# A change to a kernel

A Trainium2 kernel in raw Bass. Each change is traced through the code before it is run; then its result is given, and at the end why.

## The inputs

From the reference program:

~~~python
kernel_name = 'mk_xattn_ffn_d2_seqx_r4_788ec7'
~~~

The reference program's inputs, by name, type and shape:

~~~text
x: float32 [32, 128, 512]
ctx_2048: float32 [32, 128, 512]
L0_xattn_w: float32 [512]
L0_xattn_u: float32 [512]
L0_ffn_Wa: float32 [512, 1536]
L0_ffn_Wp: float32 [512, 512]
L0_ffn_w_std: float32 [16]
L0_ffn_w_rec: float32 [16]
L1_xattn_Wi: float32 [1536, 16]
L1_xattn_bi: float32 [16]
L1_xattn_Wf: float32 [1536, 16]
L1_xattn_bf: float32 [16]
L1_xattn_ln_scale: float32 [512]
L1_ffn_gate_w: float32 [512, 32]
L1_ffn_w_gate: float32 [32, 512, 192]
L1_ffn_w_up: float32 [32, 512, 192]
L1_ffn_w_down: float32 [32, 192, 512]
~~~

## The kernel

This version passes the check below. Parts that the changes do not touch are left out, as marked.

~~~python
from contextlib import ExitStack
import concourse.bass as bass
from concourse import mybir
F32 = mybir.dt.float32
BF16 = mybir.dt.bfloat16
F16 = mybir.dt.float16
U32 = mybir.dt.uint32
ALU = mybir.AluOpType
ACT = mybir.ActivationFunctionType
AX = mybir.AxisListType
P = 128
NEG = -1.0e30
K_SHIFT = 16.0
ROUND = 1.5 * 2.0 ** 23
U_CAP = 70.0
def build(nc, x, ctx_in, w, u, Wa, Wp, w_std, w_rec, Wi, bi, Wf, bf, ln_scale, gate_w, w_gate, w_up,
          w_down, out, NB=None, NE=None):
    B, T, D = x.shape
    H = w_std.shape[0]
    R = 8
    DH = D // H
    DS = DH - R
    KC = D // P
    E = gate_w.shape[1]
    INTER = w_gate.shape[2]
    I2 = INTER - P
    CAP = 2 * (B * T * 8 // E)
    assert T == P and H == 16 and DH == 32 and KC == 4 and E == 32 and INTER == 192
    nb, ne = NB or B, NE or E
    THRESH = 0.1
    QSCALE = float(DH) ** -0.5
    TOK = B * T
    GROUP = 2 * P
    SLOTS = E * CAP
    COLS = SLOTS // P
    WSC = 256.0
    acc_d = nc.dram_tensor("acc_scratch", [TOK + 3 * GROUP, D], F32, kind="Internal").ap()
    z_d = nc.dram_tensor("z_scratch", [TOK + GROUP, D], F32, kind="Internal").ap()
    slot_d = nc.dram_tensor("slot_scratch", [SLOTS + P, 2], U32, kind="Internal").ap()
    with ExitStack() as whole:
        def sem(name):
            return whole.enter_context(nc.semaphore(name))
        def sbw(name, shape, dt=F32):
            return whole.enter_context(nc.sbuf_tensor(name, shape, dt))
        ps = whole.enter_context(nc.psum_tensor("ps", [P, 8, 512], F32))
        counts = sbw("counts", [P, E], U32)
        with ExitStack() as ctx:
            def sb(name, shape, dt=F32):
                return ctx.enter_context(nc.sbuf_tensor(name, shape, dt))
# ... lines 50 to 289 left out
            KT_BANK = 0
            CT_BANK = 7
            YT_BANK = 3
            XN_BANK = 3
            Q_BANK = 5
            K_BANK = 0
            V_BANK = 1
            S_BANK = 4
            NM_BANK = 2
            SUM_BANK = 2
            O_BANK = 4
            PR_BANK = 4
            QT_BANK = 3
            G_BANK = 0
            RT_BANK = 3
            LT_BANK = 0
            LD_BANK = 4
            QK_BANK = 0
            VC_BANK = 1
            HT_BANK = 2
            EN_BANK = 5
            HB_BANK = 2
            ZT_BANK = 1
            R_BANK = 6
            EN_COL = 0
# ... lines 315 to 354 left out
                def load_x(i):
                    sp.wait_ge(x_free, 1)
                    sp.sem_inc(x_free, -1)
                    sp.dma_start(xt[:, :], x[bass.ds(i, 1)].rearrange("a p d -> p (a d)")).then_inc(x_loaded, 16)
                def load_ctx(i):
                    sp.wait_ge(ct_free, 1)
                    sp.sem_inc(ct_free, -1)
                    sp.dma_start(ct[:, :], ctx_in[bass.ds(i, 1)].rearrange("a p d -> p (a d)")).then_inc(ctx_loaded, 16)
                def store(i):
                    sp.wait_ge(x3_go, 1)
                    sp.sem_inc(x3_go, -1)
                    sp.dma_start(acc_d[bass.ds(i * P, P), :], x3[:, :]).then_inc(x3_stored, 16)
# ... lines 367 to 381 left out
            def _(pool):
# ... lines 383 to 412 left out
                def done(a):
                    a.then_inc(pool_step, 1)
                    pool.wait_ge(pool_step, 1)
                    pool.sem_inc(pool_step, -1)
                def put(t, value, base, pattern):
                    done(pool.affine_select(out=t, in_=t, compare_op=ALU.not_equal, fill=value, base=base, pattern=pattern,
                                            channel_multiplier=1))
# ... lines 420 to 460 left out
                def weigh_gg():
                    pool.wait_ge(e_ready, 1)
                    pool.sem_inc(e_ready, -1)
                    pool.tensor_tensor(gg[:, :, :], gam[:, :, :], ex[:, :, :], ALU.mult).then_inc(g_ready, 1)
                def weigh_cc():
                    pool.tensor_tensor(cc[:, :, :], zc[:, :, :], ex[:, :, :], ALU.mult).then_inc(cc_ready, 1)
                def add_past_weights():
                    pool.wait_ge(past_ready, 1)
                    pool.sem_inc(past_ready, -1)
                    pool.wait_ge(ctx_used, 1)
                    pool.sem_inc(ctx_used, -1)
                    pool.tensor_tensor(cc[:, :, 1:T], cc[:, :, 1:T], sq_[:, :, 0:T - 1], ALU.add).then_inc(den_ready, 1)
                def hold_ctx():
                    pool.tensor_copy(vTk[:, :, :], vT[:, :, :]).then_inc(pool_step, 1)
                    pool.wait_ge(pool_step, 1)
                    pool.sem_inc(pool_step, -1)
                    pool.sem_inc(vT_free, 1)
                def spread_ctx():
                    pool.wait_ge(kT2_free, 1)
                    pool.sem_inc(kT2_free, -1)
                    pool.tensor_copy(kT2[:, :, :], vTk[:, :, :]).then_inc(pool_step, 1)
                    pool.wait_ge(pool_step, 1)
                    pool.sem_inc(pool_step, -1)
                    pool.sem_inc(kT2_ready, 1)
# ... lines 485 to 493 left out
                def make_keys():
                    pool.wait_ge(pos_ready, 1)
                    pool.sem_inc(pos_ready, -1)
                    pool.tensor_scalar(kept[:, :], pos[:, :], float(CAP), None, ALU.is_lt)
                    pool.tensor_scalar(key3[:, :], pos[:, :], 0.5 - P / 2, 1.0 / P, ALU.add, ALU.mult)
                    pool.tensor_scalar(key2[:, :], pos[:, :], float(COLS), None, ALU.mult).then_inc(pool_step, 1)
                    pool.wait_ge(pool_step, 1)
                    pool.sem_inc(pool_step, -1)
                    pool.tensor_scalar(key3[:, :], key3[:, :], ROUND, None, ALU.add)
                    pool.tensor_tensor(kept[:, :], kept[:, :], sel[:, :], ALU.mult)
                    pool.tensor_tensor(key2[:, :], key2[:, :], slot1[:, :], ALU.add).then_inc(pool_step, 1)
# ... lines 505 to 513 left out
                def make_pairs():
# ... lines 515 to 520 left out
                    pool.sem_inc(pool_step, -1)
                    pool.tensor_scalar(miss[:, :], miss[:, :], -1.0, None, ALU.add)
                    pool.tensor_scalar(tok_f[:, :], tok_f[:, :], float(T), None, ALU.add).then_inc(pool_step, 1)
                    pool.wait_ge(pool_step, 1)
                    pool.sem_inc(pool_step, -1)
# ... lines 526 to 531 left out
                def store_pairs():
                    for k in range(8):
                        pool.indirect_dma_start(out=slot_d[:, :], out_offset=bass.IndirectOffsetOnAxis(ap=slots[:, k:k + 1], axis=0),
                                                in_=pair[:, k, :], in_offset=None).then_inc(pairs_stored, 16)
                pool.wait_ge(tabs_ready, 1)
                pool.sem_inc(tabs_ready, -1)
                pool.wait_ge(scratch_set, 80)
                pool.sem_inc(scratch_set, -80)
                def pairs_done(n):
                    pool.wait_ge(pairs_stored, n * (16 * 8))
# ... lines 542 to 575 left out
            def _(act):
# ... lines 577 to 592 left out
                def rstd_of(n, eps):
                    act.wait_ge((st0, st1, st2, st3)[n], 1)
                    act.sem_inc((st0, st1, st2, st3)[n], -1)
                    act.activation(lnv[n][:, :], mv[n][:, 1:2], ACT.Ln, bias=eps[:, :]).then_inc(act_step, 1)
                    act.wait_ge(act_step, 1)
                    act.sem_inc(act_step, -1)
                    act.activation(rstd[n][:, :], lnv[n][:, :], ACT.Exp, scale=-0.5).then_inc((rs0, rs1, rs2, rs3)[n], 1)
                def exp_k():
                    act.wait_ge(kT_ps, 1)
                    act.sem_inc(kT_ps, -1)
                    act.activation(ex[:, :, :].rearrange("p k t -> p (k t)"), ps[:, KT_BANK, :], ACT.Exp,
                                   bias=nshift[:, :]).then_inc(e_ready, 1)
                def vT_copy():
                    act.wait_ge(cT_ps, 1)
                    act.sem_inc(cT_ps, -1)
                    act.sem_inc(ct_free, 1)
                    act.wait_ge(vT_free, 1)
                    act.sem_inc(vT_free, -1)
                    act.activation(vT[:, :, :].rearrange("p k t -> p (k t)"), ps[:, CT_BANK, :], ACT.Copy).then_inc(vT_ready, 1)
                def xnT_copy():
                    act.wait_ge(xnT_ps, 1)
                    act.sem_inc(xnT_ps, -1)
                    act.activation(xnT[:, :, :].rearrange("p k t -> p (k t)"), ps[:, XN_BANK, :], ACT.Copy).then_inc(xnT_ready, 1)
                def q_copy():
                    act.wait_ge(q_ps, 1)
                    act.sem_inc(q_ps, -1)
                    act.activation(qs[:, :, :].rearrange("p k t -> p (k t)"), ps[:, Q_BANK, :], ACT.Copy)
                def k_copy():
                    act.wait_ge(k_ps, 1)
                    act.sem_inc(k_ps, -1)
                    act.activation(ks[:, :, :].rearrange("p k t -> p (k t)"), ps[:, K_BANK, :], ACT.Copy).then_inc(qk_ready, 1)
                def v_copy():
                    act.wait_ge(v_ps, 1)
                    act.sem_inc(v_ps, -1)
                    act.activation(vs[:, :], ps[:, V_BANK, :], ACT.Copy)
                def nmT_copy():
                    act.wait_ge(nmT_ps, 1)
                    act.sem_inc(nmT_ps, -1)
                    act.activation(nmT[:, :], ps[:, NM_BANK, 0:T], ACT.Copy).then_inc(nmT_ready, 1)
                def exps(r):
                    return act.activation(pT[:, r, :, :].rearrange("p c t -> p (c t)"), ps[:, S_BANK + r, :], ACT.Exp)
                def row_sum_inverse():
                    act.wait_ge(sum_ps, 1)
# ... lines 636 to 641 left out
                def qT_copy():
                    act.wait_ge(qT_ps, 1)
                    act.sem_inc(qT_ps, -1)
                    act.activation(qT[:, :, :].rearrange("p k t -> p (k t)"), ps[:, QT_BANK, :], ACT.Copy).then_inc(qT_ready, 1)
# ... lines 646 to 659 left out
                def efm_part():
                    act.wait_ge(fm_ready, 1)
                    act.sem_inc(fm_ready, -1)
                    act.activation(efm[:, :], fm[:, :], ACT.Exp, scale=-1.0).then_inc(efm_ready, 1)
                def rt_copy():
                    act.wait_ge(rt_ps, 1)
                    act.sem_inc(rt_ps, -1)
                    act.activation(Rt[:, :, :].rearrange("p c t -> p (c t)"), ps[:, RT_BANK, :], ACT.Copy).then_inc(spread_ready, 1)
                def lt_copy():
                    act.wait_ge(lt_ps, 1)
                    act.sem_inc(lt_ps, -1)
                    act.activation(Lt[:, :], ps[:, LT_BANK, 0:T], ACT.Copy)
                def exp_log_d(r):
                    return act.activation(dm[:, r, :, :].rearrange("p c t -> p (c t)"), ps[:, LD_BANK + r, :], ACT.Exp)
                def centred_copy():
                    act.wait_ge(vc_ps, 1)
                    act.sem_inc(vc_ps, -1)
                    act.activation(vc[:, :, 0:DH - 1], ps[:, VC_BANK, :].rearrange("p (h d) -> p h d", h=H)[:, :, 0:DH - 1],
                                   ACT.Copy).then_inc(vc_ready, 1)
                def hT_copy():
                    act.wait_ge(hT_ps, 1)
                    act.sem_inc(hT_ps, -1)
                    act.activation(hT[:, :, :].rearrange("p c t -> p (c t)"), ps[:, HT_BANK, :], ACT.Copy).then_inc(hT_ready, 1)
                def raw_heads():
                    return ps[:, HB_BANK:HB_BANK + 2, 0:8 * (DH + 1)].rearrange("p b (h e) -> p b h e", e=DH + 1)
                def head_squares():
                    act.wait_ge(raw_ps, 1)
# ... lines 687 to 692 left out
                def head_rstd():
                    act.wait_ge(hvar_ready, 1)
                    act.sem_inc(hvar_ready, -1)
                    act.activation(hlv[:, :], hvar2[:, :], ACT.Ln).then_inc(act_step, 1)
                    act.wait_ge(act_step, 1)
                    act.sem_inc(act_step, -1)
                    act.activation(hrs[:, :], hlv[:, :], ACT.Exp, scale=-0.5).then_inc(hrs_ready, 1)
                def zT_copy(i):
                    act.wait_ge(zT_ps, 1)
                    act.sem_inc(zT_ps, -1)
                    act.activation(zT[:, :, :].rearrange("p k t -> p (k t)"), ps[:, ZT_BANK, :], ACT.Copy).then_inc(zT_ready, 1)
                    act.dma_start(z_d[bass.ds(i * P, P), :], zn[:, :]).then_inc(zn_stored, 16)
                def router_exp():
                    act.wait_ge(nmx_ready, 1)
                    act.sem_inc(nmx_ready, -1)
                    act.activation(er[:, :], ps[:, R_BANK, 0:E], ACT.Exp, bias=nmx[:, :]).then_inc(er_ready, 1)
                def x1_copy():
                    act.wait_ge(x1_go, 1)
                    act.sem_inc(x1_go, -1)
                    act.activation(x1[:, :], x1n[:, :], ACT.Copy).then_inc(x1_ready, 1)
# ... lines 713 to 776 left out
            def _(pe):
                pe.wait_ge(const_ready, 1)
                pe.sem_inc(const_ready, -1)
                def turn(bank, src, signal):
                    for c in range(4):
                        m = pe.transpose(ps[:, bank, c * P:(c + 1) * P], src(c), ident[:, :])
                    m.then_inc(signal, 1)
                def k_turn():
                    pe.wait_ge(kn_ready, 1)
                    pe.sem_inc(kn_ready, -1)
                    turn(KT_BANK, lambda c: kn[:, c * P:(c + 1) * P], kT_ps)
                def ctx_turn():
                    pe.wait_ge(ctx_loaded, 16)
                    pe.sem_inc(ctx_loaded, -16)
                    turn(CT_BANK, lambda c: ct[:, c * P:(c + 1) * P], cT_ps)
                def y_turn():
                    pe.wait_ge(y_ready, 1)
                    pe.sem_inc(y_ready, -1)
                    turn(YT_BANK, lambda c: yy[:, c, :], yT_ps)
                def xn_turn():
                    pe.wait_ge(xn_ready, 1)
                    pe.sem_inc(xn_ready, -1)
                    turn(XN_BANK, lambda c: xn[:, c * P:(c + 1) * P], xnT_ps)
                def head_product(j, bank, signal):
                    for c in range(4):
                        for k in range(KC):
                            m = pe.matmul(ps[:, bank, c * T:(c + 1) * T],
                                          wqk[:, k, j, 4 * c:4 * c + 4, :].rearrange("p h d -> p (h d)"),
                                          xnT[:, k, :], start=(k == 0), stop=(k == KC - 1))
                    m.then_inc(signal, 1)
                def q():
                    head_product(0, Q_BANK, q_ps)
                def k():
                    head_product(1, K_BANK, k_ps)
                def v():
                    for k in range(KC):
                        m = pe.matmul(ps[:, V_BANK, :], xnT[:, k, :], wv[:, k, :], start=(k == 0), stop=(k == KC - 1))
                    m.then_inc(v_ps, 1)
                def masks(bank, mask):
                    for r in range(4):
                        pe.matmul(ps[:, bank + r, :], identb[:, :], mask[:, :, :].rearrange("p a t -> p (a t)"),
                                  start=True, stop=False, skip_group_check=True)
# ... lines 819 to 827 left out
                def max_turn():
                    pe.wait_ge(nm_ready, 1)
                    pe.sem_inc(nm_ready, -1)
                    pe.transpose(ps[:, NM_BANK, 0:T], nm[:, :], ident[:, :]).then_inc(nmT_ps, 1)
                def scores_turned():
                    masks(S_BANK, mask_st)
                    for c in range(4):
                        for r in range(4):
                            pe.matmul(ps[:, S_BANK + r, c * T:(c + 1) * T], ks[32 * r:32 * r + 32, c, :],
                                      qs[32 * r:32 * r + 32, c, :], start=False, stop=False, skip_group_check=True)
                def minus_max():
                    for c in range(4):
                        for r in range(4):
                            m = pe.matmul(ps[:, S_BANK + r, c * T:(c + 1) * T], pick[32 * r:32 * r + 32, c, :],
                                          nmT[32 * r:32 * r + 32, :], start=False, stop=True, skip_group_check=True)
                    m.then_inc(st_ps, 1)
                def row_sums():
                    for r in range(4):
                        m = pe.matmul(ps[32 * r:32 * r + 32, SUM_BANK, :], onesf[:, 0:DH],
                                      pT[:, r, :, :].rearrange("p c t -> p (c t)"), start=True, stop=True)
                    m.then_inc(sum_ps, 1)
# ... lines 849 to 855 left out
                def project():
                    pe.wait_ge(oT_ready, 1)
                    pe.sem_inc(oT_ready, -1)
                    for k in range(KC):
                        m = pe.matmul(ps[:, PR_BANK, :], oT[:, k, :], wp[:, k, :], start=(k == 0), stop=(k == KC - 1))
                    m.then_inc(att_ps, 1)
                def query_turn():
                    pe.wait_ge(qn_ready, 1)
                    pe.sem_inc(qn_ready, -1)
                    turn(QT_BANK, lambda c: qn[:, c * P:(c + 1) * P], qT_ps)
                def gates():
                    for j in range(2):
                        for k in range(KC):
                            m = pe.matmul(ps[0:48, G_BANK, 0:T], wg[:, j, k, :], (qT, kT2)[j][:, k, :],
                                          start=(j == 0 and k == 0), stop=(j == 1 and k == KC - 1))
                    m.then_inc(g_ps, 1)
                def spread_sums():
                    for c in range(4):
                        m = pe.matmul(ps[:, RT_BANK, c * T:(c + 1) * T], sel_r[:, c, :], nx17[:, :], start=True, stop=True)
                    m.then_inc(rt_ps, 1)
                def spread_gates():
                    pe.matmul(ps[:, LT_BANK, 0:T], sel_l[:, :], a17[:, :], start=True, stop=True).then_inc(lt_ps, 1)
# ... lines 878 to 884 left out
                def qk():
                    for c in range(4):
                        for r in range(4):
                            m = pe.matmul(ps[:, QK_BANK + r, c * T:(c + 1) * T], kT2[32 * r:32 * r + 32, c, :],
                                          qT[32 * r:32 * r + 32, c, :], start=True, stop=True)
                    m.then_inc(qk_ps, 1)
                def centre():
                    for c in range(4):
                        m = pe.matmul(ps[:, VC_BANK, c * P:(c + 1) * P], kT2[:, c, :], cmat[:, :], start=True, stop=True)
                    m.then_inc(vc_ps, 1)
                def head_sums():
                    for c in range(4):
                        for r in range(4):
                            m = pe.matmul(ps[32 * r:32 * r + 32, HT_BANK, c * T:(c + 1) * T], vc[:, 4 * c + r, :],
                                          cm[:, r, c, :], start=True, stop=True)
                    m.then_inc(hT_ps, 1)
                def max_back():
                    pe.wait_ge(efm_ready, 1)
                    pe.sem_inc(efm_ready, -1)
                    pe.transpose(ps[:, EN_BANK, EN_COL:EN_COL + H], efm[:, :], ident[0:H, 0:H])
# ... lines 905 to 912 left out
                def z_turn():
                    pe.wait_ge(zn_ready, 1)
                    pe.sem_inc(zn_ready, -1)
                    turn(ZT_BANK, lambda c: zn[:, c * P:(c + 1) * P], zT_ps)
                def router():
                    pe.wait_ge(zT_ready, 1)
                    pe.sem_inc(zT_ready, -1)
                    for k in range(KC):
                        m = pe.matmul(ps[:, R_BANK, 0:E], zT[:, k, :], gw[:, k, :], start=(k == 0), stop=(k == KC - 1))
                    m.then_inc(rl_ps, 1)
                def places():
                    pe.wait_ge(sel_ready, 1)
                    pe.sem_inc(sel_ready, -1)
                    pe.matmul(ps[:, R_BANK, 64:64 + E], ustrict[:, :], selb[:, :], start=True, stop=False)
                    pe.matmul(ps[:, R_BANK, 64:64 + E], onesb[:, :], selacc[:, :], start=False, stop=True).then_inc(pos_ps, 1)
# ... lines 928 to 1028 left out
            def _(dve):
# ... lines 1030 to 1032 left out
                dve.sem_inc(small_loaded, -64)
                dve.tensor_scalar(wpos[:, :], wch[:, :], 0.0, None, ALU.max).then_inc(dve_step, 1)
                dve.wait_ge(dve_step, 1)
                dve.sem_inc(dve_step, -1)
                dve.tensor_scalar(nwpos[:, :], wch[:, :], 0.0, -1.0, ALU.max, ALU.mult)
                dve.tensor_scalar(wneg[:, :], wch[:, :], 0.0, None, ALU.min).then_inc(dve_step, 1)
                dve.wait_ge(dve_step, 1)
                dve.sem_inc(dve_step, -1)
# ... lines 1041 to 1043 left out
                for k in range(KC):
                    dve.tensor_scalar(zc[:, k, :], steps[:, :], nwpos[:, k:k + 1], uw[:, k:k + 1], ALU.mult, ALU.add).then_inc(dve_step, 1)
                    dve.wait_ge(dve_step, 1)
                    dve.sem_inc(dve_step, -1)
                dve.tensor_scalar(zc[:, :, :], zc[:, :, :], U_CAP, None, ALU.min).then_inc(dve_step, 1)
                dve.wait_ge(dve_step, 1)
                dve.sem_inc(dve_step, -1)
                dve.sem_inc(tab_parts, 1)
                dve.tensor_scalar(hs_[:, 2, :], hs_[:, 1, :], THRESH, None, ALU.is_gt).then_inc(dve_step, 1)
                dve.wait_ge(dve_step, 1)
                dve.sem_inc(dve_step, -1)
                dve.tensor_scalar(hs_[:, 0:2, :], hs_[:, 0:2, :], 1e-8, None, ALU.max).then_inc(dve_step, 1)
                dve.wait_ge(dve_step, 1)
                dve.sem_inc(dve_step, -1)
# ... lines 1058 to 1060 left out
                for k in range(KC):
                    dve.tensor_scalar(dtab[:, k, :], onesf[:, :], decay[:, k:k + 1], None, ALU.mult).then_inc(dve_step, 1)
                    dve.wait_ge(dve_step, 1)
                    dve.sem_inc(dve_step, -1)
# ... lines 1065 to 1071 left out
                def stats(n, src):
                    dve.bn_stats(st[n][:, :], src).then_inc(dve_step, 1)
                    dve.wait_ge(dve_step, 1)
                    dve.sem_inc(dve_step, -1)
                    dve.bn_aggr(mv[n][:, :], st[n][:, :]).then_inc((st0, st1, st2, st3)[n], 1)
                def norm(n, src, dst, signal):
                    dve.wait_ge((rs0, rs1, rs2, rs3)[n], 1)
                    dve.sem_inc((rs0, rs1, rs2, rs3)[n], -1)
                    dve.tensor_scalar(dst, src, mv[n][:, 0:1], rstd[n][:, 0:1], ALU.subtract, ALU.mult).then_inc(signal, 1)
                def flat(t):
                    return t[:, :, :].rearrange("p k t -> p (k t)")
                def key_stats():
                    dve.wait_ge(x_loaded, 16)
                    dve.sem_inc(x_loaded, -16)
                    stats(0, xt[:, :])
                def key_norm():
                    norm(0, xt[:, :], kn[:, :], kn_ready)
                def past_weights():
                    dve.wait_ge(g_ready, 1)
                    dve.sem_inc(g_ready, -1)
                    dve.tensor_tensor_scan(flat(sq_), flat(dtab), flat(gg), 0.0, ALU.mult, ALU.add).then_inc(past_ready, 1)
# ... lines 1093 to 1099 left out
                def past_ctx():
                    dve.wait_ge(gv_ready, 1)
                    dve.sem_inc(gv_ready, -1)
                    dve.tensor_tensor_scan(flat(sp_), flat(dtab), flat(gv), 0.0, ALU.mult, ALU.add).then_inc(dve_step, 1)
                    dve.wait_ge(dve_step, 1)
                    dve.sem_inc(dve_step, -1)
                def add_past_ctx():
                    dve.tensor_tensor(cv[:, :, 1:T], cv[:, :, 1:T], sp_[:, :, 0:T - 1], ALU.add).then_inc(dve_step, 1)
                    dve.wait_ge(dve_step, 1)
                    dve.sem_inc(dve_step, -1)
                def wkv_inverse():
                    dve.wait_ge(den_ready, 1)
                    dve.sem_inc(den_ready, -1)
                    dve.reciprocal(rden[:, :, :], cc[:, :, :]).then_inc(dve_step, 1)
                    dve.wait_ge(dve_step, 1)
                    dve.sem_inc(dve_step, -1)
                def wkv_ratio():
                    dve.tensor_tensor(yy[:, :, :], cv[:, :, :], rden[:, :, :], ALU.mult).then_inc(y_ready, 1)
# ... lines 1118 to 1126 left out
                def row_max():
                    dve.wait_ge(s_ps, 1)
                    dve.sem_inc(s_ps, -1)
                    dve.tensor_reduce(nm[:, :].rearrange("p (r j) -> p r j", r=4)[:, :, 0:4],
                                      ps[:, S_BANK:S_BANK + 4, :].rearrange("p r (c t) -> p r c t", c=4), AX.X, ALU.max,
                                      negate=True).then_inc(nm_ready, 1)
                def divide_by_row_sums():
                    dve.wait_ge(o_ps, 1)
                    dve.sem_inc(o_ps, -1)
                    dve.wait_ge(rinv_ready, 1)
                    dve.sem_inc(rinv_ready, -1)
                    dve.tensor_tensor(flat(oT), ps[:, O_BANK, :], rinv[:, :], ALU.mult).then_inc(oT_ready, 1)
                def x2_free():
                    dve.wait_ge(x3_ready, 1)
                    dve.sem_inc(x3_ready, -1)
                    dve.sem_inc(x3_go, 1)
# ... lines 1143 to 1150 left out
                def gate_sums():
# ... lines 1152 to 1164 left out
                    dve.sem_inc(dve_step, -1)
                    dve.tensor_scalar(nx17[0:H, :], cmx[:, :], -1.0, None, ALU.mult).then_inc(m_ready, 1)
                    dve.tensor_tensor(fm[:, :], cum[:, :], cmx[:, :], ALU.add).then_inc(dve_step, 1)
                    dve.wait_ge(dve_step, 1)
                    dve.sem_inc(dve_step, -1)
                    dve.tensor_scalar(fm[:, :], fm[:, :], -50.0, None, ALU.max).then_inc(fm_ready, 1)
                def decayed_scores(r):
                    return dve.scalar_tensor_tensor(cm[:, r, :, :].rearrange("p c t -> p (c t)"), ps[:, QK_BANK + r, :], QSCALE,
                                                    dm[:, r, :, :].rearrange("p c t -> p (c t)"), ALU.mult, ALU.mult)
                def wide(t, n):
                    return t[:, :].unsqueeze(2).to_broadcast([P, H, n])
                def normalizer():
                    dve.wait_ge(nabs_ready, 1)
# ... lines 1178 to 1198 left out
                def third_stats():
                    stats(3, x3[:, :])
                def third_norm():
                    dve.wait_ge(zn_stored, 16)
                    dve.sem_inc(zn_stored, -16)
                    norm(3, x3[:, :], zn[:, :], zn_ready)
                def router_max():
                    dve.wait_ge(rl_ps, 1)
                    dve.sem_inc(rl_ps, -1)
                    dve.tensor_reduce(nmx[:, :], ps[:, R_BANK, 0:E], AX.X, ALU.max, negate=True).then_inc(nmx_ready, 1)
                def choose():
# ... lines 1210 to 1216 left out
                    dve.sem_inc(dve_step, -1)
                    dve.tensor_scalar(sel[:, :], er2[:, :], 0.0, None, ALU.is_lt)
                    dve.tensor_scalar(selb[:, :], er2[:, :], 0.0, None, ALU.is_lt).then_inc(sel_ready, 1)
                def take_places():
                    dve.wait_ge(pos_ps, 1)
                    dve.sem_inc(pos_ps, -1)
                    dve.tensor_copy(pos[:, :], ps[:, R_BANK, 64:64 + E]).then_inc(pos_ready, 1)
                    dve.tensor_tensor(selacc[:, :], selacc[:, :], selb[:, :], ALU.add)
# ... lines 1225 to 1321 left out
                for k in range(KC):
# ... lines 1323 to 1339 left out
                    dve.sem_inc(dve_step, -1)
                    dve.tensor_scalar(wqk[:, k, 0, :, :], wqk[:, k, 0, :, :], QSCALE, None, ALU.mult).then_inc(dve_step, 1)
                    dve.wait_ge(dve_step, 1)
                    dve.sem_inc(dve_step, -1)
# ... lines 1344 to 1371 left out
        with ExitStack() as ctx:
            def sb(name, shape, dt=F32):
                return ctx.enter_context(nc.sbuf_tensor(name, shape, dt))
            NGRP = CAP // GROUP
            USUAL = NGRP // 2 + 1
            YBUF = 3
# ... lines 1378 to 1383 left out
            dh = sb("dh", [P, 2, 2, D], F16)
            dl = sb("dl", [P, 2, 2, D], F16)
            slot_t = sb("slot_t", [P, COLS, 2], U32)
            rows_now = sb("rows_now", [P, 2], U32)
            wts_now = sb("wts_now", [P, 2])
            m_add = sb("m_add", [P, YBUF, 2], U32)
            xg = [sb(f"xg{b}", [P, 2, D]) for b in range(USUAL)]
            xh = sb("xh", [P, KC, GROUP], F16)
            xl = sb("xl", [P, KC, GROUP], F16)
            s1 = sb("s1", [P, GROUP])
            s2 = sb("s2", [I2, GROUP])
            h1 = sb("h1", [P, GROUP])
            h2 = sb("h2", [I2, GROUP])
            hh1 = sb("hh1", [P, GROUP], F16)
            hx2 = sb("hx2", [P, GROUP], F16)
            hl1 = sb("hl1", [P, GROUP], F16)
            y = sb("y", [P, YBUF, 2, D])
            w_loaded = sem("w_loaded")
            w_staged = sem("w_staged")
            hi_ready = sem("hi_ready")
            hi_down_ready = sem("hi_down_ready")
            slots_loaded = sem("slots_loaded")
            wh_ready0 = sem("wh_ready0")
            wh_ready1 = sem("wh_ready1")
            landed = [sem(f"rows_landed{b}") for b in range(USUAL)]
            rows_free = [sem(f"rows_free{b}") for b in range(USUAL)]
            rows_ps_act = sem("rows_ps_act")
            rows_ps_dve = sem("rows_ps_dve")
            xh_low_k = sem("xh_low_k")
            xh_low_k_pe = sem("xh_low_k_pe")
            xh_high_k_pe = sem("xh_high_k_pe")
            xl_ready = sem("xl_ready")
            gate2_ps = sem("gate2_ps")
            gate_ps = sem("gate_ps")
            up_ps = sem("up_ps")
            s2_ready = sem("s2_ready")
            s_ready = sem("s_ready")
            hx2_ready = sem("hx2_ready")
            hh1_ready = sem("hh1_ready")
            hl1_ready = sem("hl1_ready")
            y_ps = sem("y_ps")
            wy_ready = [sem(f"wy_ready{h}") for h in range(2)]
            added = [[sem(f"added{k}_{h}") for h in range(2)] for k in range(YBUF)]
            copied = sem("copied")
            id_ready = sem("id_ready")
            slots_ready = sem("slots_ready")
            all_added = sem("all_added")
            wh_ready = (wh_ready0, wh_ready1)
            block2 = ctx.enter_context(nc.Block())
            PARTS = ((0, 2 * P, 0, P), (2 * P, 2 * INTER, P, INTER))
            def in_parts(t, j, c0, c1):
                return t[:, j, :, c0:c1].rearrange("p k (s n) -> p k s n", s=2)
            def pairs_of_experts(eng, expert):
                with nc.Fori(0, ne // 2 - 1, engines=[eng.engine], hint_back_edge=True) as i:
                    for j in range(2):
                        expert(2 * i + j, j, True)
                for j in range(2):
                    expert(ne - 2 + j, j, j == 0)
            def count_of(eng, e):
                return eng.value_load(counts[0:1, bass.ds(e, 1)], min_val=1, max_val=CAP)
            def y_buffer(g):
                return YBUF - 1 if g == 0 else g % 2
            def written_out_groups(eng, n, group):
                for g in range(2, USUAL):
                    with eng.If(n > g * GROUP):
                        group(g, g)
                with eng.If(n > USUAL * GROUP):
                    group(USUAL, 2)
                    with eng.Fori(USUAL + 1, NGRP) as g:
                        with eng.If(n > g * GROUP):
                            group(g, 3)
            @block2.sync
            def _(sp):
                def load(e):
                    for n, src in enumerate((w_gate, w_up)):
                        sp.dma_start(wst[:, :, n, :], src[bass.ds(e, 1)].rearrange("a (k p) n -> p (a k) n", p=P)).then_inc(w_loaded, 16)
                    v_ = w_down[bass.ds(e, 1)].rearrange("a i d -> (a i) d")
                    sp.dma_start(wdst[:, 0, :], v_[0:P, :]).then_inc(w_loaded, 16)
                    sp.dma_start(wdst[0:I2, 1, :], v_[P:INTER, :]).then_inc(w_loaded, 16)
                sp.dma_start(slot_t[:, :, :], slot_d[0:SLOTS, :].rearrange("(p s) c -> p s c", p=P)).then_inc(slots_loaded, 16)
                load(0)
                with sp.Fori(1, ne) as e:
                    sp.wait_ge(w_staged, 1)
                    sp.sem_inc(w_staged, -1)
                    load(e)
                sp.wait_ge(w_staged, 1)
                sp.sem_inc(w_staged, -1)
                sp.wait_ge(all_added, 1)
                sp.sem_inc(all_added, -1)
                sp.dma_start(out.rearrange("b t d -> (b t) d"), acc_d[0:TOK, :]).then_inc(copied, 16)
                sp.wait_ge(copied, 16)
            @block2.gpsimd
            def _(pool):
                def gather(b, rows):
                    pool.wait_ge(rows_free[b], 1)
                    pool.sem_inc(rows_free[b], -1)
                    for h in range(2):
                        pool.indirect_dma_start(out=xg[b][:, h, :], out_offset=None, in_=z_d[:, :],
                                                in_offset=bass.IndirectOffsetOnAxis(ap=rows(h), axis=0)).then_inc(landed[b], 16)
                n_added = [pool.alloc_register(f"n_scattered{k}") for k in range(YBUF)]
                for k in range(YBUF):
                    pool.reg_mov(n_added[k], 0)
                def scatter(k, h):
                    pool.indirect_dma_start(out=acc_d[:, :], out_offset=bass.IndirectOffsetOnAxis(ap=m_add[:, k, h:h + 1], axis=0),
                                            in_=y[:, k, h, :], in_offset=None, compute_op=ALU.add).then_inc(added[k][h], 16)
                def add_rows(k):
                    pool.reg_add(n_added[k], n_added[k], 16)
                    for h in range(2):
                        pool.wait_ge(wy_ready[h], 1)
                        pool.sem_inc(wy_ready[h], -1)
                        scatter(k, h)
                def first_scatter(k):
                    pool.reg_add(n_added[k], n_added[k], 16)
                    for h in range(2):
                        scatter(k, h)
                def earlier_experts_added():
                    n_ = [pool.snap(n_added[k], min_val=16, max_val=16 * (E * NGRP + 2)) for k in range(YBUF)]
                    for k in range(YBUF):
                        for h in range(2):
                            pool.wait_ge(added[k][h], n_[k])
                def gather_group(e, g, b):
                    col = e * (CAP // P) + 2 * g
                    gather(b, lambda h: slot_t[:, col + h, 0:1])
                def expert(e):
                    n = pool.value_load(counts[0:1, e:e + 1], min_val=1, max_val=CAP)
                    with pool.If(n > 2 * GROUP):
                        gather_group(e, 2, 2)
                    add_rows(y_buffer(0))
                    with pool.If(n > 3 * GROUP):
                        gather_group(e, 3, 3)
                    earlier_experts_added()
                    add_rows(y_buffer(1))
                    if e + 1 < ne:
                        gather_group(e + 1, 0, 0)
                    with pool.If(n > 2 * GROUP):
                        with pool.If(n > 4 * GROUP):
                            gather_group(e, 4, 4)
                        add_rows(y_buffer(2))
                    if e + 1 < ne:
                        gather_group(e + 1, 1, 1)
                    with pool.If(n > 3 * GROUP):
                        with pool.If(n > USUAL * GROUP):
                            gather_group(e, USUAL, 2)
                        add_rows(y_buffer(3))
                    for g in range(4, USUAL + 1):
                        with pool.If(n > g * GROUP):
                            add_rows(y_buffer(g))
                    for g in range(USUAL + 1, NGRP):
                        with pool.If(n > g * GROUP):
                            gather_group(e, g, 3)
                            add_rows(y_buffer(g))
                pool.memset(zero_i[:, :], 0.0)
                for t_ in (hh1, hx2, hl1):
                    pool.memset(t_[:, :], 0.0)
                pool.memset(dh[:, 1, :, :], 0.0)
                pool.memset(dl[:, 1, :, :], 0.0)
                pool.memset(y[:, :, :, :], 0.0)
                pool.memset(wts_now[:, :], 0.0)
                for n, t_ in enumerate((rows_now[:, :], m_add[:, 0, :], m_add[:, 1, :], m_add[:, 2, :])):
                    pool.iota(t_.bitcast(mybir.dt.int32), pattern=[[P, 2]], base=TOK + n % 3 * GROUP, channel_multiplier=1).then_inc(pool_step, 1)
                    pool.wait_ge(pool_step, 1)
                    pool.sem_inc(pool_step, -1)
                pool.affine_select(out=ident[:, :], in_=zero_i[:, :], compare_op=ALU.not_equal, fill=1.0, base=0,
                                   pattern=[[-1, P]], channel_multiplier=1).then_inc(pool_step, 1)
                pool.wait_ge(pool_step, 1)
                pool.sem_inc(pool_step, -1)
                pool.sem_inc(id_ready, 2)
                for b in range(USUAL):
                    pool.sem_inc(rows_free[b], 1)
                first_scatter(y_buffer(0))
                pool.wait_ge(slots_loaded, 16)
                pool.sem_inc(slots_loaded, -16)
                pool.sem_inc(slots_ready, 1)
                gather_group(0, 0, 0)
                gather_group(0, 1, 1)
                first_scatter(1)
                first_scatter(0)
                for e in range(ne):
                    expert(e)
                add_rows(y_buffer(0))
            @block2.tensor
            def _(pe):
                n_landed = [pe.alloc_register(f"n_landed{b}") for b in range(USUAL)]
                for b in range(USUAL):
                    pe.reg_mov(n_landed[b], 0)
                def turn(b):
                    pe.reg_add(n_landed[b], n_landed[b], 32)
                    pe.wait_ge(landed[b], pe.snap(n_landed[b], min_val=32, max_val=32 * E * NGRP))
                    for bank, signal in ((0, rows_ps_act), (1, rows_ps_dve)):
                        for n in range(2):
                            k = 2 * bank + n
                            for h in range(2):
                                c0 = n * GROUP + h * P
                                m = pe.transpose(ps[:, bank, c0:c0 + P], xg[b][:, h, k * P:(k + 1) * P], ident[:, :])
                        m.then_inc(signal, 1)
                def down(j, b=None):
                    pe.wait_ge(hx2_ready, 2)
                    pe.sem_inc(hx2_ready, -2)
                    for h in range(2):
                        o, t = ps[:, 5 + h, :], slice(h * P, h * P + P)
                        m = pe.matmul(o, hx2[:, t], dh[:, j, 1, :], start=True, stop=False)
                        if h == 0 and b is not None:
                            m.then_inc(rows_free[b], 1)
                        pe.matmul(o, hx2[0:I2, t], dl[0:I2, j, 1, :], start=False, stop=False)
                    pe.wait_ge(hh1_ready, 1)
                    pe.sem_inc(hh1_ready, -1)
                    for h in range(2):
                        o, t = ps[:, 5 + h, :], slice(h * P, h * P + P)
                        pe.matmul(o, hh1[:, t], dh[:, j, 0, :], start=False, stop=False)
                        pe.matmul(o, hh1[:, t], dl[:, j, 0, :], start=False, stop=False)
                    pe.wait_ge(hl1_ready, 1)
                    pe.sem_inc(hl1_ready, -1)
                    for h in range(2):
                        o, t = ps[:, 5 + h, :], slice(h * P, h * P + P)
                        pe.matmul(o, hl1[:, t], dh[:, j, 0, :], start=False, stop=True).then_inc(y_ps, 1)
                def gate_up(j):
                    def with_xh(c0, dst):
                        for k in range(KC):
                            pe.matmul(ps[:, dst, 0:GROUP], wh[:, j, k, c0:c0 + P], xh[:, k, :], start=(k == 0), stop=False)
                            pe.matmul(ps[:, dst, 0:GROUP], wl[:, j, k, c0:c0 + P], xh[:, k, :], start=False, stop=False)
                    def with_xl(c0, dst, signal):
                        for k in range(KC):
                            m = pe.matmul(ps[:, dst, 0:GROUP], wh[:, j, k, c0:c0 + P], xl[:, k, :], start=False,
                                          stop=(k == KC - 1))
                        m.then_inc(signal, 1)
                    pe.wait_ge(xh_low_k_pe, 1)
                    pe.sem_inc(xh_low_k_pe, -1)
                    pe.wait_ge(xh_high_k_pe, 1)
                    pe.sem_inc(xh_high_k_pe, -1)
                    with_xh(2 * P, 3)
                    with_xh(0, 2)
                    pe.wait_ge(xl_ready, 1)
                    pe.sem_inc(xl_ready, -1)
                    with_xl(2 * P, 3, gate2_ps)
                    with_xl(0, 2, gate_ps)
                    with_xh(P, 4)
                    with_xl(P, 4, up_ps)
                def expert(e, j, more):
                    turn(0)
                    down(1 - j, 0)
                    pe.wait_ge(wh_ready[j], 1)
                    pe.sem_inc(wh_ready[j], -1)
                    gate_up(j)
                    def group(g, b):
                        turn(b)
                        down(j, b)
                        gate_up(j)
                    group(1, 1)
                    n = count_of(pe, e)
                    written_out_groups(pe, n, group)
                pe.wait_ge(id_ready, 1)
                pe.sem_inc(id_ready, -1)
                pe.sem_inc(hx2_ready, 2)
                pe.sem_inc(hh1_ready, 1)
                pe.sem_inc(hl1_ready, 1)
                pairs_of_experts(pe, expert)
                down(1)
            @block2.scalar
            def _(act):
                n_added = [act.alloc_register(f"n_added{k}") for k in range(YBUF)]
                for k in range(YBUF):
                    act.reg_mov(n_added[k], 0)
                def split_gate_up(j):
                    act.wait_ge(w_loaded, 64)
                    act.sem_inc(w_loaded, -64)
                    for c0, c1, n0, n1 in PARTS:
                        a = act.activation(in_parts(wh, j, c0, c1), wst[:, :, :, n0:n1], ACT.Copy, scale=WSC)
                    a.then_inc(hi_ready, 1)
                def split_down(j):
                    act.activation(dh[:, j, 0, :], wdst[:, 0, :], ACT.Copy, scale=WSC)
                    act.activation(dh[I2:2 * I2, j, 1, :], wdst[0:I2, 1, :], ACT.Copy, scale=WSC)
                    act.activation(dh[0:I2, j, 1, :], wdst[0:I2, 1, :], ACT.Copy, scale=WSC).then_inc(hi_down_ready, 1)
                def all_scattered(k):
                    act.reg_add(n_added[k], n_added[k], 16)
                    n_ = act.snap(n_added[k], min_val=16, max_val=16 * (E * NGRP + 2))
                    for h in range(2):
                        act.wait_ge(added[k][h], n_)
                def weigh(k):
                    all_scattered(k)
                    act.activation(m_add[:, k, :], rows_now[:, :], ACT.Copy)
                    for h in range(2):
                        act.wait_ge(y_ps, 1)
                        act.sem_inc(y_ps, -1)
                        act.activation(y[:, k, h, :], ps[:, 5 + h, :], ACT.Copy, scale=wts_now[:, h:h + 1])\
                           .then_inc((wy_ready[0], act_step)[h], 1)
                    act.wait_ge(act_step, 1)
                    act.sem_inc(act_step, -1)
                    act.sem_inc(wy_ready[1], 1)
                def note(col):
                    act.activation(rows_now[:, :], slot_t[:, bass.ds(col, 2), 0], ACT.Copy)
                    act.activation(wts_now[:, :], slot_t[:, bass.ds(col, 2), 1].bitcast(F32), ACT.Copy).then_inc(act_step, 1)
                    act.wait_ge(act_step, 1)
                    act.sem_inc(act_step, -1)
                def group(col, k, split=None):
                    act.wait_ge(rows_ps_act, 1)
                    act.sem_inc(rows_ps_act, -1)
                    act.activation(xh[:, 0:2, :], ps[:, 0, :].rearrange("p (k t) -> p k t", k=2), ACT.Copy).then_inc(xh_low_k, 1)
                    if split is not None:
                        split()
                    weigh(k)
                    note(col)
                    act.wait_ge(gate2_ps, 1)
                    act.sem_inc(gate2_ps, -1)
                    act.activation(s2[:, :], ps[0:I2, 3, 0:GROUP], ACT.Silu, scale=1.0 / WSC).then_inc(s2_ready, 1)
                    act.wait_ge(gate_ps, 1)
                    act.sem_inc(gate_ps, -1)
                    act.activation(s1[:, :], ps[:, 2, 0:GROUP], ACT.Silu, scale=1.0 / WSC).then_inc(s_ready, 1)
                def expert(e, j, more):
                    c0 = e * (CAP // P)
                    group(c0, y_buffer(0), (lambda: split_gate_up(1 - j)) if more else None)
                    group(c0 + 2, y_buffer(1), (lambda: split_down(1 - j)) if more else None)
                    n = count_of(act, e)
                    with act.Fori(1, NGRP // 2) as two:
                        for g in range(2):
                            with act.If(n > two * (2 * GROUP) + g * GROUP):
                                group(c0 + two * 4 + 2 * g, y_buffer(2 + g))
                act.preload_act_table_set("silu_and_others")
                split_gate_up(0)
                split_down(0)
                act.wait_ge(id_ready, 1)
                act.sem_inc(id_ready, -1)
                act.wait_ge(slots_ready, 1)
                act.sem_inc(slots_ready, -1)
                pairs_of_experts(act, expert)
                weigh(y_buffer(0))
                for k in range(YBUF):
                    all_scattered(k)
                act.sem_inc(all_added, 1)
            @block2.vector
            def _(dve):
                def split_low(j):
                    dve.wait_ge(hi_ready, 1)
                    dve.sem_inc(hi_ready, -1)
                    for c0, c1, n0, n1 in PARTS:
                        dve.scalar_tensor_tensor(in_parts(wl, j, c0, c1), wst[:, :, :, n0:n1], WSC, in_parts(wh, j, c0, c1),
                                                 ALU.mult, ALU.subtract)
                def split_low_down(j):
                    dve.wait_ge(hi_down_ready, 1)
                    dve.sem_inc(hi_down_ready, -1)
                    dve.scalar_tensor_tensor(dl[:, j, 0, :], wdst[:, 0, :], WSC, dh[:, j, 0, :], ALU.mult, ALU.subtract)
                    dve.scalar_tensor_tensor(dl[0:I2, j, 1, :], wdst[0:I2, 1, :], WSC, dh[0:I2, j, 1, :],
                                             ALU.mult, ALU.subtract).then_inc(dve_step, 1)
                    dve.wait_ge(dve_step, 1)
                    dve.sem_inc(dve_step, -1)
                    dve.sem_inc(wh_ready[j], 1)
                    dve.sem_inc(w_staged, 1)
                def gated(up, s, hi, hi_signal, full, low, low_signal):
                    dve.scalar_tensor_tensor(hi, up, 1.0 / WSC, s, ALU.mult, ALU.mult).then_inc(hi_signal, 1)
                    dve.scalar_tensor_tensor(full, up, 1.0 / WSC, s, ALU.mult, ALU.mult).then_inc(dve_step, 1)
                    dve.wait_ge(dve_step, 1)
                    dve.sem_inc(dve_step, -1)
                    dve.tensor_tensor(low, full, hi, ALU.subtract).then_inc(low_signal, 1)
                def group(split=None):
                    dve.wait_ge(rows_ps_dve, 1)
                    dve.sem_inc(rows_ps_dve, -1)
                    dve.tensor_copy(xh[:, 2:4, :], ps[:, 1, :].rearrange("p (k t) -> p k t", k=2)).then_inc(xh_high_k_pe, 1)
                    dve.wait_ge(xh_low_k, 1)
                    dve.sem_inc(xh_low_k, -1)
                    dve.sem_inc(xh_low_k_pe, 1)
                    dve.tensor_tensor(xl[:, 0:2, :], ps[:, 0, :].rearrange("p (k t) -> p k t", k=2), xh[:, 0:2, :],
                                      ALU.subtract).then_inc(dve_step, 1)
                    dve.wait_ge(dve_step, 1)
                    dve.sem_inc(dve_step, -1)
                    dve.tensor_tensor(xl[:, 2:4, :], ps[:, 1, :].rearrange("p (k t) -> p k t", k=2), xh[:, 2:4, :],
                                      ALU.subtract).then_inc(xl_ready, 1)
                    if split is not None:
                        split()
                    dve.wait_ge(s2_ready, 1)
                    dve.sem_inc(s2_ready, -1)
                    gated(ps[I2:2 * I2, 3, 0:GROUP], s2[:, :], hx2[0:I2, :], hx2_ready, h2[:, :], hx2[I2:2 * I2, :], hx2_ready)
                    dve.wait_ge(s_ready, 1)
                    dve.sem_inc(s_ready, -1)
                    dve.wait_ge(up_ps, 1)
                    dve.sem_inc(up_ps, -1)
                    gated(ps[:, 4, 0:GROUP], s1[:, :], hh1[:, :], hh1_ready, h1[:, :], hl1[:, :], hl1_ready)
                def expert(e, j, more):
                    group((lambda: split_low(1 - j)) if more else None)
                    group((lambda: split_low_down(1 - j)) if more else None)
                    n = count_of(dve, e)
                    written_out_groups(dve, n, lambda g, b: group())
                split_low(0)
                split_low_down(0)
                pairs_of_experts(dve, expert)
_INS = ['x', 'ctx_2048', 'L0_xattn_w', 'L0_xattn_u', 'L0_ffn_Wa', 'L0_ffn_Wp', 'L0_ffn_w_std', 'L0_ffn_w_rec',
        'L1_xattn_Wi', 'L1_xattn_bi', 'L1_xattn_Wf', 'L1_xattn_bf', 'L1_xattn_ln_scale', 'L1_ffn_gate_w',
        'L1_ffn_w_gate', 'L1_ffn_w_up', 'L1_ffn_w_down']
def kernel(**inputs):
    import numpy as _np
    import concourse.bacc as _bacc
    from concourse import mybir as _mybir
    from concourse.bass_utils import run_bass_kernel_spmd as _run
    nc = _bacc.Bacc("TRN2", target_bir_lowering=False, num_devices=1)
    arrays, args = {}, []
    for name in _INS:
        a = _np.ascontiguousarray(inputs[name])
        arrays[f"in_{name}_dram"] = a
        args.append(nc.dram_tensor(f"in_{name}_dram", a.shape, _mybir.dt.from_np(a.dtype), kind="ExternalInput").ap())
    out = nc.dram_tensor("out_0_dram", (32, 128, 512), _mybir.dt.float32, kind="ExternalOutput").ap()
    build(nc, *args, out)
    r = _run(nc, [arrays], core_ids=[0])
    return r.results[0]["out_0_dram"]
~~~

## The check

Each version is built for the chip and then run in the instruction-level simulator with its race detector on. The run must end, and the outputs must be finite and agree with the reference within bounds. A version can fail by a data race, a semaphore race, a deadlock, NaN or inf, wrong values, a read of memory that it has not written, or a refusal by the build. The simulator fills memory that was never written with NaN and refuses most reads of bytes that still belong to an earlier tile.

## Change 1, to the kernel above

~~~diff
--- before.py
+++ after.py
@@ -1584,7 +1584,7 @@
                         m = pe.matmul(o, hx2[:, t], dh[:, j, 1, :], start=True, stop=False)
                         if h == 0 and b is not None:
                             m.then_inc(rows_free[b], 1)
-                        pe.matmul(o, hx2[0:I2, t], dl[0:I2, j, 1, :], start=False, stop=False)
+                        pe.matmul(o, hx2[:, t], dl[:, j, 1, :], start=False, stop=False)
                     pe.wait_ge(hh1_ready, 1)
                     pe.sem_inc(hh1_ready, -1)
                     for h in range(2):
@@ -1733,7 +1733,7 @@
                     dve.wait_ge(dve_step, 1)
                     dve.sem_inc(dve_step, -1)
                     dve.tensor_tensor(low, full, hi, ALU.subtract).then_inc(low_signal, 1)
-                def group(split=None):
+                def group(split=None, look=None):
                     dve.wait_ge(rows_ps_dve, 1)
                     dve.sem_inc(rows_ps_dve, -1)
                     dve.tensor_copy(xh[:, 2:4, :], ps[:, 1, :].rearrange("p (k t) -> p k t", k=2)).then_inc(xh_high_k_pe, 1)
@@ -1746,6 +1746,7 @@
                     dve.sem_inc(dve_step, -1)
                     dve.tensor_tensor(xl[:, 2:4, :], ps[:, 1, :].rearrange("p (k t) -> p k t", k=2), xh[:, 2:4, :],
                                       ALU.subtract).then_inc(xl_ready, 1)
+                    n = look() if look is not None else None
                     if split is not None:
                         split()
                     dve.wait_ge(s2_ready, 1)
@@ -1756,10 +1757,10 @@
                     dve.wait_ge(up_ps, 1)
                     dve.sem_inc(up_ps, -1)
                     gated(ps[:, 4, 0:GROUP], s1[:, :], hh1[:, :], hh1_ready, h1[:, :], hl1[:, :], hl1_ready)
+                    return n
                 def expert(e, j, more):
                     group((lambda: split_low(1 - j)) if more else None)
-                    group((lambda: split_low_down(1 - j)) if more else None)
-                    n = count_of(dve, e)
+                    n = group((lambda: split_low_down(1 - j)) if more else None, lambda: count_of(dve, e))
                     written_out_groups(dve, n, lambda g, b: group())
                 split_low(0)
                 split_low_down(0)
~~~

### Trace

1. The diff, in order.
 - Hunk 1, `down`: the second matmul per half becomes `hx2[:, t]` × `dl[:, j, 1, :]` instead of `[0:I2]` on both. It touches `hx2`, `dl`, and banks 5 and 6.
 - Hunks 2 and 3, DVE `group`: new argument `look`, called after the `xl_ready` instruction and before `split()`, result kept in `n`.
 - Hunk 4: `group` returns `n`. `expert` takes `n` from its second group, so `count_of(dve, e)` moves to mid-group. It touches `counts[0:1, e]` and a DVE register.

2. Shapes of hunk 1. `I2 = INTER - P` = 192 - 128 = 64. The stationary operand goes from [64, 128] to [128, 128] F16, and the moving one from [64, 512] to [128, 512] F16. The output is still one 2 KiB bank, `ps[:, 5 + h, :]`, on 128 partitions. Both operands start at partition 0 and contract over 128 rows, as the matmul before them does. The instruction is legal, and `start=False` still follows that bank's `start=True`.

3. Are `hx2[64:128]` rows written and ordered? `gated(..., hx2[0:I2, :], hx2_ready, h2[:, :], hx2[I2:2 * I2, :], hx2_ready)` increments once for the high half and once for the low half; PE waits `hx2_ready` for 2. Before the first trip `pool.memset(t_[:, :], 0.0)` covers all of `hx2`, and the PE's own `sem_inc(hx2_ready, 2)` follows `id_ready`. The next overwrite by DVE waits `s2_ready`, which follows `gate2_ps`, a later PE matmul; the Trainium skill states in its TensorE page that matmuls complete in program order. The wider read of `hx2` is ordered.

4. Who writes `dl[64:128, j, 1, :]`? The printed writers of `dl` are:
 - `pool.memset(dl[:, 1, :, :], 0.0)`: index 1 of the axis of size 2 that is `j`. This gives j = 1, both chunks, all partitions.
 - `dl[:, j, 0, :]` in `split_low_down`: chunk 0, all partitions.
 - `dl[0:I2, j, 1, :]` in `split_low_down`: chunk 1, partitions 0 to 63 only.
 So for j = 1, rows 64 to 127 of chunk 1 are zero for ever. For j = 0 they have no writer. The lines left out just before `dh = sb("dh", ...)` precede the allocation of `dl`, and every block body after it is printed.

5. Does `dh` differ? For `dh`, ScalarE writes both `dh[I2:2 * I2, j, 1, :]` and `dh[0:I2, j, 1, :]`, so the first matmul's full 128 rows were sound. `dl` has no such duplicate.

6. Trips on PE. Start: `id_ready`, then expert(0, j=0).
 - `turn(0)`, `down(1, 0)`: reads `dl[:, 1, 1, :]`, rows 64:128 zero, `hx2` zero. Finite.
 - `gate_up(0)`, then `group(1, 1)`: `turn(1)`, `down(0, 1)`. It reads `dl[:, 0, 1, :]`; rows 0:64 were written by `split_low_down(0)`, behind `wh_ready[0]`. Rows 64:128 are unwritten under this name.
 - Middle trips: every even expert's groups repeat `down(0, b)`, and the next odd expert begins with `down(1 - 1, 0)` = `down(0)`. The last `down(1)` uses the zero rows.
 The faulty read thus occurs on expert 0's second group, on every schedule.

7. Could the value be harmless? It is multiplied by `hx2[64:128]`, the residual `full - hi`, generally nonzero. Even a zero factor would not cancel a NaN. The bytes are either fresh memory, filled with NaN, or leftovers of the first `ExitStack`'s tensors, released before the second began. Either way this is a read of data the tile never received. If the read were allowed, NaN or garbage would enter banks 5 and 6, then `y`, then `acc_d`.

8. Hunks 2 to 4: is the count available and the register alive? `counts` is allocated under `whole` and nothing in block 2 writes it. The load for `e` now precedes `split_low_down`, but `n` is still produced in the same loop body before `written_out_groups(dve, n, ...)`. No `If` separates them. The first `group` passes no `look` and returns None, unused; the lambda `group()` is likewise. With `more` false, `split` is None while `look` still runs. DVE neighbours: the `xl` subtraction with `xl_ready` before, `hi_down_ready` or `s2_ready` waits after; no semaphore count changes and no cycle arises.

9. Ranking. The DVE move closes cleanly. The widened `dl` operand reads rows 64:128 for j = 0 with no writer, certain at the first `down(0, 1)`. The forecast is a refused or flagged read of unwritten or stale memory, with NaN on the way as the next most likely label.

Verdict before the run: it reads memory that it has not written, or goes out of bounds (chance of passing: 3 in 100).

### Result

The version read memory that it had not written, or went out of bounds.

~~~text
RuntimeError: Attempt to read data for sbuf tensor dl (id: 156) accessed memory that's potentially conflicting with
  - wqk (line 49, 
~~~

## Trying a fix

Steps 4 and 6 found it. The cut message names `dl` (id 156) as the tensor read and `wqk` (line 49, the first stack's `sb` return) as the former owner. Rows 64 to 127 of `dl[:, 0, 1, :]` need zeros, ordered before PE's first read and disjoint from DVE's unordered start-up writes.

~~~diff
--- before.py
+++ after.py
@@ -1538,4 +1538,5 @@
                 pool.memset(dh[:, 1, :, :], 0.0)
                 pool.memset(dl[:, 1, :, :], 0.0)
+                pool.memset(dl[I2:2 * I2, 0, 1, :], 0.0)
                 pool.memset(y[:, :, :, :], 0.0)
                 pool.memset(wts_now[:, :], 0.0)
~~~

The new memset covers exactly the 64 rows without a writer. It precedes the waited `pool_step` increments and `id_ready`, on which PE waits, and leaves `dl[0:I2, 0, 1, :]` and chunk 0 to DVE. Zero rows add nothing to the product, and no later instruction writes them. No count or allocation changes. The remaining risks are a detector that ignores partitions when it compares Pool's and DVE's writes, and a fault in the moved count load; both look small. Chance of passing: 93 in 100.

The patched version failed with a data race.

~~~text
RaceCondition: Serialization hazard (Pool instruction with Q7 core 4 writing SBUF partitions 64-79 then Pool instruction with Q7 core 0 writing SBUF partitions 64-79): the earlier instruction is Pool instruction #1069 and engine Pool is only synchronized with Pool instructions through #1063 when the current instruction issues; two Q7 cores both reading, or both writing, the same 16 SBUF partitions at the same time can corrupt data and hang the Pool engine (seen on trn2 hardware). Make the Pool engine wait for the earlier instruction's completion before it issues the current one.
Earlier instruction:
I-3919 :  PL Memset out=[dt.float16@dl_set+1024:[[2048, 128], [1, 1024]]] mode=Const constant=0 
Current instruction:
I-3920 :  PL Memset out=[dt.float16@dl_set+131584:[[2048, 64], [1, 512]]] mode=Const constant=0 
~~~

### A second try, on top of the first

The unwritten read is no longer reported, but the first patch fell short: its memset brings the new fault. I-3919 fills `dl[:, 1, :, :]` on 128 partitions, so Q7 core 4 has partitions 64 to 79. I-3920 starts at partition 64, so cores are counted from there and core 0 has those same 16 partitions. The bytes differ, yet the hazard concerns the partitions. Pool was synchronized only through #1063 and the earlier instruction is #1069, so nothing held the second back. The other side has the same slip: the next memset, `y[:, :, :, :]`, is full again and gives 64 to 79 back to core 4. Here the repair makes Pool wait before and after the half-height memset. Balanced `pool_step` waits do so, as the `iota` loop already does.

~~~diff
--- before.py
+++ after.py
@@ -1537,6 +1537,10 @@
                     pool.memset(t_[:, :], 0.0)
                 pool.memset(dh[:, 1, :, :], 0.0)
-                pool.memset(dl[:, 1, :, :], 0.0)
-                pool.memset(dl[I2:2 * I2, 0, 1, :], 0.0)
+                pool.memset(dl[:, 1, :, :], 0.0).then_inc(pool_step, 1)
+                pool.wait_ge(pool_step, 1)
+                pool.sem_inc(pool_step, -1)
+                pool.memset(dl[I2:2 * I2, 0, 1, :], 0.0).then_inc(pool_step, 1)
+                pool.wait_ge(pool_step, 1)
+                pool.sem_inc(pool_step, -1)
                 pool.memset(y[:, :, :, :], 0.0)
                 pool.memset(wts_now[:, :], 0.0)
~~~

Both neighbours of the half-height memset are now separated from it by a completion wait, and each core finishes the memsets before #1069 first, so the first wait covers those too. Each added increment is taken back, so `pool_step` enters the `iota` loop at zero. `id_ready` still follows all the zeroing. What remains is a fault that the start-up abort hid, in the moved count load or the wider matmul; the trace argues against one. Chance of passing: 94 in 100.

The patched version passed the check.

The run confirms that zeros in the missing rows and the two Pool waits are enough, and that the moved count load and wider matmul hide no further fault the check finds; the patched version was not run on a chip. The run of the first patch stopped at the start-up memsets of block 2, so it did not test the read. The patch cures both faults and keeps the whole change. No run tested the second wait alone.

## Why change 1 failed

Two rules decide the case. The check refuses most reads of bytes that a tensor has not written and that still belong to an earlier one; in the passing kernel the operands `hx2[0:I2, t], dl[0:I2, j, 1, :]` kept off these rows.

The second rule concerns Pool: its Q7 cores are counted from the operand's start partition, and program order does not hold one core back for another. The Trainium skill's GPSIMD page says that consecutive Pool instructions are no barrier between the cores. The passing kernel's printed start-up memsets in block 2 all begin at partition 0, so each core kept its own 16 partitions.

A chip (not run) would be harmed by the change alone: by the code, stale bytes read as F16 would multiply the residuals in `hx2[64:128]` and be summed into banks 5 and 6. The first patch would add a hazard that is real on trn2.

The trace in hindsight. The forecast was right. Step 4 decided it, by listing the printed writers of `dl`, and step 6 placed the first faulty read. The message settles the alternative left open in step 7: the bytes were leftovers of an earlier tensor, and the read was refused there. The patched version keeps the moved `count_of` unchanged, which agrees with step 8 as far as the simulator goes. The trace had no cause to weigh the Q7 cores, since the change itself touches no Pool instruction; that fault came with the first patch.

To carry over. When a matmul operand is widened to all 128 partitions, list the writers of the added rows for each value of every buffer index, since a memset may cover one half of a double buffer and leave the other unwritten. When the missing rows are filled on Pool from another start partition, put completion waits between that memset and its full-height neighbours.
